# A change to a kernel

A Trainium2 kernel in raw Bass. Each change is traced through the code before it is run; then its result is given, and at the end why.

## The inputs

From the reference program:

~~~python
kernel_name = 'mk_gnn_resnorm_d1_gnn_r8_99b27d'
_drawn_inputs = setup_inputs
def setup_inputs(seed: int=0):
    np.random.seed(seed)
    _w = jnp.asarray
    def _rec_inputs():
        import jax
        import jax.numpy as jnp
        _gk = jax.random.key(seed)
        x = -0.0003713 + 1 * jax.random.normal(jax.random.fold_in(_gk, 1), (6250, 128), jnp.float32)
        _s = jax.random.randint(jax.random.fold_in(_gk, 2), (100000,), 0, 6250, jnp.int32)
        _d = jax.random.randint(jax.random.fold_in(_gk, 3), (100000,), 0, 6250, jnp.int32)
        _loop = jnp.arange(6250, dtype=jnp.int32)
        src = jnp.concatenate([_s, _d, _loop])
        dst = jnp.concatenate([_d, _s, _loop])
        _o = jnp.argsort(dst, stable=True)
        src = src[_o]
        dst = dst[_o]
        edge_attr_128 = 5.93493e-05 + 1.00006 * jax.random.normal(jax.random.fold_in(_gk, 11), (206250, 128), jnp.float32)
        return (x, src, dst, edge_attr_128)
    x, src, dst, edge_attr_128 = _rec_inputs()
    def _L0_gnn_setup():
        import jax, jax.numpy as jnp
        import numpy as np
        N_NODES = 12500
        N_EDGES = 75000
        HIDDEN = 128
        key = jax.random.key(seed)
        ks = jax.random.split(key, 12)
        s = 0.05
        x = jax.random.normal(ks[0], (N_NODES, HIDDEN), dtype=jnp.float32)
        edge_index = jax.random.randint(ks[1], (2, N_EDGES), 0, N_NODES, dtype=jnp.int64)
        edge_features = jax.random.normal(ks[2], (N_EDGES, HIDDEN), dtype=jnp.float32)
        global_feat = jax.random.normal(ks[3], (1, HIDDEN), dtype=jnp.float32)
        W_c = jax.random.normal(ks[4], (3 * HIDDEN, HIDDEN), dtype=jnp.float32) * s
        b_c = jnp.zeros((HIDDEN,), dtype=jnp.float32)
        W1 = jax.random.normal(ks[5], (HIDDEN, HIDDEN), dtype=jnp.float32) * s
        b1 = jnp.zeros((HIDDEN,), dtype=jnp.float32)
        W2 = jax.random.normal(ks[6], (HIDDEN, HIDDEN), dtype=jnp.float32) * s
        b2 = jnp.zeros((HIDDEN,), dtype=jnp.float32)
        W3 = jax.random.normal(ks[7], (HIDDEN, HIDDEN), dtype=jnp.float32) * s
        b3 = jnp.zeros((HIDDEN,), dtype=jnp.float32)
        return {'x': x, 'edge_index': edge_index, 'edge_features': edge_features, 'global_feat': global_feat, 'W_c': W_c, 'b_c': b_c, 'W1': W1, 'b1': b1, 'W2': W2, 'b2': b2, 'W3': W3, 'b3': b3}
    _L0_gnn_all = _L0_gnn_setup()
    _L0_gnn_in = {k: v for k, v in _L0_gnn_all.items() if k in ('global_feat', 'W_c', 'b_c', 'W1', 'b1', 'W2', 'b2', 'W3', 'b3')}
    del _L0_gnn_all
    return {'x': x, 'src': src, 'dst': dst, 'edge_attr_128': edge_attr_128, 'L0_gnn_global_feat': _L0_gnn_in['global_feat'], 'L0_gnn_W_c': _L0_gnn_in['W_c'], 'L0_gnn_b_c': _L0_gnn_in['b_c'], 'L0_gnn_W1': _L0_gnn_in['W1'], 'L0_gnn_b1': _L0_gnn_in['b1'], 'L0_gnn_W2': _L0_gnn_in['W2'], 'L0_gnn_b2': _L0_gnn_in['b2'], 'L0_gnn_W3': _L0_gnn_in['W3'], 'L0_gnn_b3': _L0_gnn_in['b3']}
def setup_inputs(seed=0):
    import zlib
    import numpy as np
    out = dict(_drawn_inputs(seed))
    spreads = {'L0_gnn_b_c': (0.0, 0.8),
     'L0_gnn_b1': (0.0, 0.8),
     'L0_gnn_b2': (0.0, 0.303),
     'L0_gnn_b3': (0.0, 0.1)}
    factors = {}
    for name, (base, spread) in spreads.items():
        noise = np.random.default_rng([zlib.crc32(name.encode()), seed]).standard_normal(out[name].shape)
        drawn = base * np.exp(spread * noise) if base else spread * noise
        out[name] = jnp.asarray(drawn.astype(out[name].dtype))
    for name, factor in factors.items():
        out[name] = (out[name] * factor).astype(out[name].dtype)
    return out
~~~

## The kernel

This version passes the check below. Parts that the changes do not touch are left out, as marked.

~~~python
import concourse.bass as bass
# ... lines 2 to 8 stand in the diff
    P = 128
    N, D = x.shape
    E = src.shape[0]
    TP = 128
    COLS = E // TP
    REST = E - COLS * TP
    TILES = COLS + 1
    ROWS = 3
    TPB = 2
    NBAT = TILES // TPB
    SLOTS = 120
    K = -(-N // P)
    KS = K + 1
    ROWF = D + 1
    BLK = ROWS * ROWF
    CB = 4
# ... lines 25 to 31 stand in the diff
    JB = -(-NBAT // STREAMS) * STREAMS
    TURNS = JB // STREAMS
    HALF = JB // 2
    GAP = ROWS
# ... lines 36 to 43 stand in the diff
    TSHIFT = 9
    assert TROWS == 1 << TSHIFT
    STEPS = -(-((E + K * (STREAMS * GAP + TROWS - 1)) // TROWS) // MS) * MS
    SURE = -(-(E + K * STREAMS * GAP) // TROWS)
    MOST = (E + K * (STREAMS * GAP + TROWS - 1)) // TROWS
    SPARE = 512
    SPT = 4
    SPARES = -(-(MOST - SURE) // SPT)
    END_GAP = GAP - 1 + QR
    FAR = (SPT * SPARES + 1) * TROWS
    JUNK = (MOST + 2) * TROWS + FAR + STREAMS * SPARE
    DROWS = JUNK + TROWS
    UNIT = 3
    RUNITS = ROWF // UNIT
    assert ROWF % UNIT == 0 and SLOTS * ROWS + ROWS <= SPARE and DROWS * RUNITS < 1 << 24 and STEPS <= 512
    NP_ = 125
# ... lines 60 to 69 left out
    with ctx:
        def sb(name, shape, dt=fp32):
            return ctx.enter_context(nc.sbuf_tensor(name, shape, dt))
        def sem(name):
            return ctx.enter_context(nc.semaphore(name))
        ident = sb("ident", [P, P + 1])
        tri = sb("tri", [P, P])
        tri16 = sb("tri16", [P, P], f16)
        ones16 = sb("ones16", [P, P], f16)
        tri_at16 = sb("tri_at16", [P, ODD + P], f16)
        ident2_16 = sb("ident2_16", [P, 2, K], f16)
        keys_k = sb("keys_k", [P, K], f16)
        block_no = sb("block_no", [P, P], f16)
        slot_no = sb("slot_no", [P, ROWS, SLOTS], f16)
        node_no = sb("node_no", [P, P], f16)
        tile_no = sb("tile_no", [P, STEPS], f16)
        part_row = sb("part_row", [P, 1])
        gap_rows = sb("gap_rows", [P, 1])
        far_rows = sb("far_rows", [P, 1])
        back_no = sb("back_no", [P, 1])
# ... lines 90 to 97 stand in the diff
        def carve(words, dt=fp32):
            a = arena[:, at[0]:at[0] + words]
            at[0] += words
            return a if dt == fp32 else a.bitcast(dt)
        ids_i = carve(TILES, i32)
        local1 = carve(TILES)
        key16 = carve(TILES // 2, f16)
        feat = carve(XS * CB * TPB * ROWF).rearrange("p (s t f) -> p s t f", s=XS, f=ROWF)
        perm = carve(4 * TPB * ROWS * SLOTS).rearrange("p (s t n) -> p s t n", s=4, t=TPB)
        rows = carve(STREAMS * BLK).rearrange("p (s n) -> p s n", s=STREAMS)
        border = carve(JB)
# ... lines 109 to 120 stand in the diff
        small = sb("small", [P, 12])
        small_i = sb("small_i", [P, 2], i32)
        small16 = sb("small16", [P, 1], f16)
# ... lines 124 to 128 left out
        spare_at = sb("spare_at", [P, SPARES], i32)
        end_now = sb("end_now", [P, 1], i32)
        spare_now = sb("spare_now", [P, 1], i32)
# ... lines 132 to 139 stand in the diff
        members = sb("members", [P, MS, QR * ROWF])
        mark = sb("mark", [P, 4, QR, P])
        staged = sb("staged", [P, 4, P])
# ... lines 143 to 157 left out
        ones = sb("ones", [1, P])
# ... lines 159 to 169 left out
        mv = sb("mv", [P, 2, CH, 2])
        var = sb("var", [P, 2, CH])
        logv = sb("logv", [P, 2, CH])
# ... lines 173 to 184 stand in the diff
        masks_set = sem("masks_set")
        tables16_set = sem("tables16_set")
        shifted = sem("shifted")
        keys_made = sem("keys_made")
        local_a = sem("local_a")
        local_made = sem("local_made")
        hot_counts_made = sem("hot_counts_made")
        hot_counted = sem("hot_counted")
# ... lines 193 to 199 stand in the diff
        boff1_made = sem("boff1_made")
        gaps_added = sem("gaps_added")
        scanned = sem("scanned")
# ... lines 203 to 205 left out
        base_a = sem("base_a")
# ... lines 207 to 209 left out
        rise_done = sem("rise_done")
        goto_a = sem("goto_a")
        starts_made = sem("starts_made")
        window_done = sem("window_done")
        window_made = sem("window_made")
        gap_at_made = sem("gap_at_made")
        diagonal_made = sem("diagonal_made")
        ends_done = sem("ends_done")
        ends_copied = sem("ends_copied")
        end_a = sem("end_a")
# ... lines 220 to 226 stand in the diff
        ends_zeroed = sem("ends_zeroed")
        spares_zeroed = sem("spares_zeroed")
        feats_loaded = [sem(f"feats_loaded{s}") for s in range(2)]
        rest_loaded = sem("rest_loaded")
        locals_set = sem("locals_set")
        hot_made = sem("hot_made")
        ranked = sem("ranked")
        picked_made = sem("picked_made")
        slot_made = sem("slot_made")
        perm_made = sem("perm_made")
        moved = sem("moved")
# ... lines 238 to 244 stand in the diff
        marked = sem("marked")
        apart_made = sem("apart_made")
        last_marked = sem("last_marked")
# ... lines 248 to 253 left out
        ones_set = sem("ones_set")
# ... lines 255 to 284 left out
        def wait(eng, s, value):
            if not isinstance(value, int) or value > 0:
                eng.wait_ge(s, value)
        def halves(a):
            return [a[:, h * HALF:(h + 1) * HALF] for h in range(2)]
        def chunk_batches(c):
            return min(CB, NBAT - c * CB)
        block = ctx.enter_context(nc.Block())
        @block.sync
        def _(sp):
# ... lines 295 to 304 left out
            sp.wait_ge(zeros_set, 1)
            sp.dma_start(buckets[MOST * TROWS:STEPS * TROWS, :].rearrange("(p r) f -> p (r f)", p=P),
                         zero_src[:, 0:(STEPS - MOST) * QR * ROWF]).then_inc(last_zeroed, 16)
            for s in range(XS, 2 * XS):
                sp.wait_ge(moved, (s + 1 - XS) * CB)
                load(s, s - XS, s // 2)
            with sp.Fori(2, BODIES) as i:
                for s in range(XS):
                    sp.wait_ge(moved, i * BODY + (s + 1 - XS) * CB)
                    load(i * XS + s, s, i * (XS // 2) + s // 2)
            for c in range(BODIES * XS, CHUNKS):
                sp.wait_ge(moved, (c + 1 - XS) * CB)
                if c < CHUNKS - 1:
                    load(c, c % XS, c // 2)
            s, n = c % XS, (NBAT - c * CB) * TPB - 1
            sp.wait_ge(feats_loaded[s % 2], c // 2 * 16)
# ... lines 321 to 327 stand in the diff
                sp.dma_start(members[:, m, :],
                             buckets[bass.ds(s * TROWS, TROWS), :].rearrange("(p r) f -> p (r f)", r=QR))\
                  .then_inc(members_loaded[m], 16)
# ... lines 331 to 335 left out
            with sp.Fori(1, STEPS // MS) as i:
                for m in range(MS):
                    sp.wait_ge(summed, i * MS + (m + 1 - MS))
                    load_members(i * MS + m, m)
            for c, (t0, nt) in enumerate(chunks):
                sp.wait_ge(normed, t0 + nt)
# ... lines 342 to 345 left out
            sp.wait_ge(out_sent, 32 * NCH)
        @block.gpsimd
        def _(pool):
# ... lines 349 to 368 stand in the diff
            pool.affine_select(out=ident[:, :], in_=ident[:, :], compare_op=ALU.not_equal, fill=1.0, base=-1,
                               pattern=[[1, P + 1]], channel_multiplier=-1).then_inc(masks_set, 1)
            pool.affine_select(out=gap_rows[:, :], in_=gap_rows[:, :], compare_op=ALU.not_equal,
# ... lines 372 to 395 stand in the diff
                pool.wait_ge(end_taken, i + 1)
                if not isinstance(i, int):
                    pool.nop(nofuse=True)
                pool.indirect_dma_start(
                    units, bass.IndirectOffsetOnAxis(ap=end_now[:, :], axis=0),
                    zero_src[:, 0:QR * ROWF], None).then_inc(ends_zeroed, 16)
            def spare_tiles(i):
                wait(pool, spares_zeroed, i * 16)
                pool.tensor_copy(spare_now[:, :], spare_at[:, bass.ds(i, 1)]).then_inc(spare_taken, 1)
# ... lines 405 to 407 left out
                pool.indirect_dma_start(
                    units, bass.IndirectOffsetOnAxis(ap=spare_now[:, :], axis=0),
                    zero_src[:, :], None).then_inc(spares_zeroed, 16)
            def scatter(g, c, s, b):
                o = s % 2 * CB + b
# ... lines 413 to 418 stand in the diff
                    units, bass.IndirectOffsetOnAxis(ap=index[0:SLOTS, s, b:b + 1], axis=0),
                    rows[0:SLOTS, o, :], None).then_inc(scattered[o], 16)
# ... lines 421 to 451 left out
            def normalise(c):
                t0, nt = chunks[c]
                pool.wait_ge(shift_ready, c + 1)
                for t in range(nt):
                    part = xn[:, (t0 + t) * D:(t0 + t + 1) * D]
# ... lines 457 to 461 left out
        def _(dve):
# ... lines 463 to 466 left out
            for h in range(2):
# ... lines 468 to 471 left out
                dve.tensor_copy(key16[0:TP, a:b], local1.bitcast(i32)[0:TP, a:b]).then_inc(keys_made, 1)
            def masks():
                dve.wait_ge(masks_set, 4)
                dve.wait_ge(ones_set, 9)
                eye = ident[:, 1:P + 1]
                dve.tensor_copy(tri16[:, :], tri[:, :]).then_inc(tables16_set, 1)
# ... lines 478 to 508 stand in the diff
            dve.wait_ge(gaps_added, 1)
            by_list, incl_by_list = (a[0:KS, :].rearrange("p (c s) -> p s c", s=STREAMS) for a in (count_f, incl_f))
            for o in range(STREAMS):
                wait(dve, scanned, o)
                dve.tensor_tensor_scan(incl_by_list[:, o, :], tmp_f[0:KS, 0:TURNS], by_list[:, o, :],
                                       0.0 if o == 0 else incl_by_list[:, o - 1, TURNS - 1:TURNS],
                                       ALU.mult, ALU.add).then_inc(scanned, 1)
            dve.wait_ge(scanned, STREAMS)
# ... lines 517 to 522 left out
            dve.tensor_copy(small16[0:KS, 0:1], small_i[0:KS, 0:1]).then_inc(tiles_made, 1)
            dve.wait_ge(base_done, 1)
            dve.tensor_copy(small[0:KS, 0:1], ps[0:KS, SMALL, 0:1]).then_inc(base_a, 1)
# ... lines 526 to 530 left out
            dve.tensor_scalar(gap_at[0:K, :], incl_f[0:K, JB - STREAMS:JB], small[0:K, 2:3], float(RUNITS),
                              ALU.add, ALU.mult).then_inc(gap_at_made, 1)
            dve.wait_ge(base_made, 2)
            dve.scalar_tensor_tensor(tmp_f[0:KS, :], incl_f[0:KS, :], small[0:KS, 1:2], count_f[0:KS, :],
                                     ALU.add, ALU.subtract).then_inc(places_a, 1)
            dve.tensor_copy(small[0:KS, 5:6], small_i[0:KS, 0:1]).then_inc(base_a, 1)
            dve.wait_ge(base_a, 2)
            dve.tensor_tensor(small[0:KS, 3:4], small[0:KS, 0:1], small[0:KS, 5:6], ALU.add).then_inc(base_a, 1)
            dve.tensor_tensor(small[0:KS, 4:5], small[0:KS, 2:3], incl_f[0:KS, JB - 1:JB], ALU.add).then_inc(base_a, 1)
            dve.wait_ge(base_a, 4)
            eye = ident[0:KS, 1:KS + 1]
            dve.tensor_scalar(diagonal[0:KS, 0, :], eye, small[0:KS, 3:4], float(TROWS), ALU.mult, ALU.mult)\
               .then_inc(diagonal_made, 1)
            dve.tensor_scalar(diagonal[0:KS, 1, :], eye, small[0:KS, 4:5], None, ALU.mult).then_inc(diagonal_made, 1)
# ... lines 545 to 571 stand in the diff
                dve.wait_ge(end_a, 1)
                dve.scalar_tensor_tensor(end_f[:, 1, :], tile_ends[:, 1, :], float(GAP - 1), end_f[:, 0, :],
                                         ALU.add, ALU.is_le).then_inc(end_b, 1)
                dve.tensor_scalar(spare_at[:, :], spare_no[:, :], tile_ends[:, 0, K - 1:K], float(RUNITS), ALU.add, ALU.mult)\
                   .then_inc(end_at_made, 1)
                dve.tensor_scalar(end_f[:, 0, :], end_f[:, 0, :], junk_no[:, :], None, ALU.subtract).then_inc(end_a, 1)
                dve.wait_ge(end_a, 2)
                dve.wait_ge(end_b, 1)
                dve.tensor_tensor(end_f[:, 0, :], end_f[:, 0, :], end_f[:, 1, :], ALU.mult).then_inc(end_c, 1)
# ... lines 581 to 593 stand in the diff
                wait(dve, slot_made, c)
                dve.tensor_tensor(picked[0:TP, 0:n, :],
                                  hotc[0:TP, s % 2, :, :, :].rearrange("p b t k -> p (b t) k")[:, 0:n, :],
# ... lines 597 to 599 left out
                wait(dve, perm_made, (c - 1) * (CB * TPB))
                dve.tensor_reduce(slot_f[0:TP, s % 2, 0:n], picked[0:TP, 0:n, :], AX.X, ALU.add).then_inc(slot_made, 1)
            def permutation(g, b, c, s):
                wait(dve, moved, g - 3)
                if b == 0:
                    dve.wait_ge(slot_made, c + 1)
                for t in range(TPB):
# ... lines 607 to 640 stand in the diff
                if b == 2 and (not last or c + 1 < CHUNKS):
# ... lines 642 to 661 stand in the diff
            dve.tensor_tensor(x3, x3, b3all[0:NP_, :].unsqueeze(1).to_broadcast([NP_, NT, D]), ALU.add)\
               .then_inc(xb_ready, 1)
            def mark_nodes(s, m, turn):
                dve.wait_ge(members_loaded[m], turn * 16 + 16)
                wait(dve, summed, s - 3)
                for r in range(QR - 1):
                    last = dve.tensor_scalar(mark[:, m % 4, r, :], node_no[:, :],
                                             members[:, m, r * ROWF + D:(r + 1) * ROWF], None, ALU.is_equal)
                last.then_inc(marked, 1)
# ... lines 671 to 675 left out
            def softplus(layer, c):
                n = chunks[c][1] * NP_
                dve.wait_ge(log_done[layer], c + 1)
                dve.scalar_tensor_tensor(act_h[:, layer, c % 2, 0:n], act_z[:, layer, c % 2, 0:n], 0.0,
                                         act_a[:, layer, c % 2, 0:n], ALU.max, ALU.add).then_inc(hidden[layer], 1)
            def residual(c):
                t0, nt = chunks[c]
                part = xn[:, t0 * D:(t0 + nt) * D]
# ... lines 684 to 699 left out
            def rstd(c):
# ... lines 701 to 713 left out
                dve.tensor_tensor(r, sq, r0, ALU.mult).then_inc(rstd_ready, 1)
# ... lines 715 to 723 left out
        def _(act):
# ... lines 725 to 729 left out
                act.dma_start(c_sb[:, :], v.rearrange("(k a) -> k a", a=1)).then_inc(weights_loaded, 16)
            act.dma_start(b3row[:, :], b3.rearrange("(a k) -> a k", a=1)).then_inc(weights_loaded, 16)
# ... lines 732 to 746 stand in the diff
            def set_locals(c, s):
                wait(act, moved, (c + 1 - XS) * CB)
                n = (CB if not isinstance(c, int) else chunk_batches(c)) * TPB
                if not isinstance(c, int):
                    act.nop(nofuse=True)
                act.activation(feat[0:TP, s, 0:n, D], local1[0:TP, bass.ds(c * (CB * TPB), n)], ACT.Copy)\
                   .then_inc(locals_set, 1)
# ... lines 754 to 768 stand in the diff
                        take(i * BODY + (s * CB + b), b, i * XS + s, s, i * (XS // 2) + s // 2)
            take_body(0)
# ... lines 771 to 775 left out
            act.activation(wcT[:, :, :], ps[:, 4, 0:2 * D], ACT.Copy).then_inc(turned_w_copied, 1)
            act.wait_ge(const_c_done, 1)
            act.activation(const_c[:, :], ps[:, 6, 0:1], ACT.Identity, bias=col_bc[:, :]).then_inc(const_c_ready, 1)
            act.wait_ge(b3_spread, 1)
            act.activation(b3all[:, :], ps[:, 7, 0:D], ACT.Copy).then_inc(b3_ready, 1)
            act.wait_ge(folded, 1)
            act.activation(wxa[:, :, :], ps[:, 5, 2 * D:4 * D], ACT.Copy).then_inc(folded_ready, 1)
            act.wait_ge(const_1_done, 1)
            act.activation(const_1[:, :], ps[:, 6, 1:2], ACT.Identity, bias=col_b1[:, :]).then_inc(const_1_ready, 1)
            act.wait_ge(const_1_ready, 1)
            def log1p_exp(layer, c):
# ... lines 787 to 791 left out
                bias = (const_1, col_b2)[layer]
# ... lines 793 to 810 left out
            def last_apart(s, m, turn):
                act.wait_ge(members_loaded[m], turn * 16 + 16)
                wait(act, last_marked, s - 1)
                act.activation(apart[:, m % 2, :], node_no[:, :], ACT.Abs, scale=-1.0,
                               bias=members[:, m, QR * ROWF - 1:QR * ROWF]).then_inc(apart_made, 1)
# ... lines 816 to 820 left out
            def act_step(s, m, turn):
                ends = isinstance(s, int)
# ... lines 823 to 847 left out
        def _(pe):
            pe.wait_ge(bucket_set, 2)
            for k in range(K):
                pe.wait_ge(hot_counts_made, k + 1)
                for h in range(2):
                    n = (HALF, NBAT - HALF)[h]
                    for t in range(TPB):
                        mm = pe.matmul(ps[0:K, CNT + h, 0:n], to_bucket[0:TP, K - 1 - k:2 * K - 1 - k],
                                       of_bucket[0:TP, k % 3, h * HALF * TPB:(h * HALF + n) * TPB]
# ... lines 857 to 871 stand in the diff
            pe.matmul(ps[0:KS, SMALL, 0:1], tri16[0:KS, 0:KS], small16[0:KS, 0:1], start=True, stop=True)\
# ... lines 873 to 887 stand in the diff
                pe.wait_ge(hot_made, c + 1)
                wait(pe, slot_made, c - 1)
                out_ = ps[0:TP, RANK + s % 2, 0:n].rearrange("p (b t k) -> p b t k", b=nb, t=TPB)
# ... lines 891 to 896 left out
                for b in range(0, nb, 2):
                    mm = pe.matmul(out_[:, b:b + 2, :, :], pair16[:, bass.ds(c * (CB // 2) + b // 2, 1)].to_broadcast([P, TP]),
                                   ident2_16[:, :, :].unsqueeze(2).to_broadcast([P, 2, TPB, K]), start=False,
                                   stop=(b + 2 == nb))
                mm.then_inc(ranked, 1)
            def move(g, b, c, s, turn, at):
                if b == 0:
                    pe.wait_ge(feats_loaded[s % 2], turn * 16 + 16)
# ... lines 905 to 907 left out
                wait(pe, rows_ready, g - 3)
                pe.wait_ge(perm_made, g * TPB + TPB)
                for r in range(ROWS):
                    for t in range(TPB):
                        mm = pe.matmul(ps[0:SLOTS, MOVED + b, r * ROWF:(r + 1) * ROWF],
                                       perm[0:TP, b, t, r * SLOTS:(r + 1) * SLOTS],
# ... lines 914 to 942 stand in the diff
                        for b in range(CB):
                            work(i * BODY + j * (2 * CB) + (s * CB + b), b, i * XS + j * 2 + s, s,
                                 i * (XS // 2) + j, j * 2 + s)
# ... lines 946 to 948 left out
            pe.wait_ge(index_ready, CHUNKS)
            pe.wait_ge(slot_made, CHUNKS)
            eye = ident[:, 1:P + 1]
            pe.wait_ge(weights_loaded, 16 * 9)
            for part in range(2):
                mm = pe.matmul(ps[:, 4, part * D:(part + 1) * D], wc[:, part, :], eye, start=True, stop=True)
            mm.then_inc(turned_w, 1)
            pe.matmul(ps[:, 6, 0:1], wc[:, 2, :], col_glob[:, :], start=True, stop=True).then_inc(const_c_done, 1)
            pe.matmul(ps[:, 7, 0:D], ones[:, :], b3row[:, :], start=True, stop=True).then_inc(b3_spread, 1)
            pe.wait_ge(turned_w_copied, 1)
            for part in range(2):
                mm = pe.matmul(ps[:, 5, (2 + part) * D:(3 + part) * D], wcT[:, part, :], w1[:, :],
# ... lines 961 to 967 left out
            def sum_members(s, m):
# ... lines 969 to 971 left out
                for r in range(QR):
                    mm = pe.matmul(ps[:, m, 0:P], members[:, m, r * ROWF:r * ROWF + D], mark[:, m % 4, r, :],
# ... lines 974 to 996 left out
            def linear3(c):
                pe.wait_ge(hidden[1], c + 1)
                wait(pe, resid_done, c - 1)
                for t in range(chunks[c][1]):
                    mm = pe.matmul(ps[0:NP_, LIN3 + c % 2, t * D:(t + 1) * D],
# ... lines 1002 to 1030 left out
~~~

## The check

Each version is built for the chip and then run in the instruction-level simulator with its race detector on. The run must end, and the outputs must be finite and agree with the reference within bounds. A version can fail by a data race, a semaphore race, a deadlock, NaN or inf, wrong values, a read of memory that it has not written, or a refusal by the build. The simulator fills memory that was never written with NaN and refuses most reads of bytes that still belong to an earlier tile.

## Change 1, to the kernel above

~~~diff
--- before.py
+++ after.py
@@ -2,7 +2,7 @@
 from concourse import mybir
 from contextlib import ExitStack
 def gnn_bucketed_edge_sum_mlp_layernorm(nc, x, xT, src, feats, glob, W_c, b_c, W1, b1, W2, b2, W3, b3, out):
-    fp32, f16, bf16, i32 = mybir.dt.float32, mybir.dt.float16, mybir.dt.bfloat16, mybir.dt.int32
+    fp32, f16, i32 = mybir.dt.float32, mybir.dt.float16, mybir.dt.int32
     ALU = mybir.AluOpType
     ACT = mybir.ActivationFunctionType
     AX = mybir.AxisListType
@@ -25,7 +25,7 @@
     XS = 4
     BODY = CB * XS
     RS = 8
-    RC = 2
+    AHEAD = RS + 3
     BODIES = (NBAT - 1) // BODY
     CHUNKS = -(-NBAT // CB)
     STREAMS = 2 * CB
@@ -36,8 +36,7 @@
     ODD = 64
     assert NBAT * TPB == TILES and NBAT - HALF <= HALF <= 512
     assert (TP * TPB + K * (ROWS - 1)) // ROWS <= SLOTS <= P and ROWS * ROWF <= 512
-    THIRD = {2: 256, 3: 171}[ROWS]
-    assert all((n + ROWS - 1) * THIRD >> 9 == -(-n // ROWS) for n in range(TP * TPB + 1))
+    assert ROWS == 3
     MS = 8
     QR = 4
     TROWS = QR * P
@@ -90,8 +89,10 @@
         junk_no = sb("junk_no", [P, 1])
         spare_no = sb("spare_no", [P, SPARES])
         ones32 = sb("ones32", [P, P])
-        differ = sb("differ", [P, KS])
-        arena_words = max(2 * TILES + TILES // 2 + XS * CB * TPB * ROWF + 4 * TPB * ROWS * SLOTS + STREAMS * BLK + 6 * JB + STEPS,
+        differ = sb("differ", [P, P])
+        before16 = sb("before16", [P, P], f16)
+        zero_col = sb("zero_col", [P, 1])
+        arena_words = max(2 * TILES + TILES // 2 + XS * CB * TPB * ROWF + 4 * TPB * ROWS * SLOTS + STREAMS * BLK + 5 * JB + STEPS,
                           N + 3 * 4 * 4 * NP_)
         arena = sb("arena", [P, arena_words + 64])
         at = [0]
@@ -109,12 +110,11 @@
         count_f = carve(JB)
         incl_f = carve(JB)
         tmp_f = carve(JB)
-        tmp_i = carve(JB, i32)
         whole16 = carve(JB // 2, f16)
         pair16 = carve(HALF // 2, f16)
         starts16 = carve(-(-STEPS // 2), f16)[:, 0:STEPS]
         assert at[0] <= arena_words + 64
-        goto3 = sb("goto3", [P, JB, 3], bf16)
+        goto16 = sb("goto16", [P, JB], f16)
         hotc = sb("hotc", [P, 2, CB, TPB, K], f16)
         of_bucket = sb("of_bucket", [P, 3, TILES], f16)
         to_bucket = sb("to_bucket", [P, 2 * K - 1], f16)
@@ -132,8 +132,7 @@
         window = sb("window", [1, STEPS], i32)
         slot_f = sb("slot_f", [P, 2, CB * TPB])
         picked = sb("picked", [P, CB * TPB, K])
-        reach = sb("reach", [P, RC, CB, P], bf16)
-        index_f = sb("index_f", [P, 2, CB])
+        reach = sb("reach", [P, RS, P], f16)
         index = sb("index", [P, XS, CB], i32)
         sums = sb("sums", [P, KS * P])
         zero_src = sums[:, 0:SPT * QR * ROWF]
@@ -173,12 +172,13 @@
         guess = sb("guess", [P, 2, CH])
         newt = sb("newt", [P, 2, 3, CH])
         ps = ctx.enter_context(nc.psum_tensor("ps", [P, 8, 512], fp32))
-        CNT, BOFF, RISE, SMALL, WINDOW = 0, 2, 4, 6, 7
+        CNT, BOFF, RISE, SMALL, PAIRS, WINDOW = 0, 2, 4, 6, 7, 3
         MOVED, RANK, GOTO = 0, 4, 6
         LIN1, LIN2, LIN3 = 2, 4, 6
         ids_loaded = sem("ids_loaded")
         pads_set = sem("pads_set")
         iota_set = sem("iota_set")
+        zero_made = sem("zero_made")
         zeros_set = sem("zeros_set")
         consts_set = sem("consts_set")
         bucket_set = sem("bucket_set")
@@ -193,7 +193,6 @@
         counts_a = sem("counts_a")
         counts_b = sem("counts_b")
         thirds_a = sem("thirds_a")
-        thirds_b = sem("thirds_b")
         whole_made = sem("whole_made")
         boff_done = sem("boff_done")
         border_made = sem("border_made")
@@ -220,7 +219,6 @@
         end_b = sem("end_b")
         end_c = sem("end_c")
         end_at_made = sem("end_at_made")
-        gaps_zeroed = sem("gaps_zeroed")
         last_zeroed = sem("last_zeroed")
         end_taken = sem("end_taken")
         spare_taken = sem("spare_taken")
@@ -238,7 +236,6 @@
         rows_ready = sem("rows_ready")
         reach_made = sem("reach_made")
         reach_used = sem("reach_used")
-        index_a = sem("index_a")
         index_ready = sem("index_ready")
         scattered = [sem(f"scattered{o}") for o in range(STREAMS)]
         members_loaded = [sem(f"members_loaded{s}") for s in range(MS)]
@@ -321,7 +318,7 @@
             sp.dma_start(feat[0:REST, s, n, 0:D], feats[COLS * TP:E, :]).then_inc(rest_loaded, 16)
             sp.dma_start(feat[0:TP, s, 0:n, 0:D], feats_v[:, COLS - n:COLS, :]).then_inc(feats_loaded[s % 2], 16)
             for o in range(STREAMS):
-                sp.wait_ge(scattered[o], (NBAT - o + STREAMS - 1) // STREAMS * 16)
+                sp.wait_ge(scattered[o], (NBAT - o + STREAMS - 1) // STREAMS * 16 + 16)
             sp.wait_ge(ends_zeroed, 16 * BODIES)
             sp.wait_ge(spares_zeroed, 16 * SPARES)
             def load_members(s, m):
@@ -349,20 +346,11 @@
             pool.iota(ids_i[:, COLS:TILES], [[0, 1]], base=K * P, channel_multiplier=0).then_inc(pads_set, 1)
             pool.iota(keys_k[:, :], [[1, K]], base=0, channel_multiplier=0,
                       allow_small_or_imprecise_dtypes=True).then_inc(iota_set, 1)
-            pool.memset(sums[:, :], 0.0).then_inc(zeros_set, 1)
-            pool.memset(ones16[:, :], 1.0).then_inc(ones_set, 1)
-            pool.memset(ones[:, :], 1.0).then_inc(ones_set, 1)
-            pool.memset(ones32[:, :], 1.0).then_inc(ones_set, 1)
-            pool.memset(goto3[:, :, :], 0.0).then_inc(ones_set, 1)
-            pool.memset(count_f[:, :], 0.0).then_inc(ones_set, 1)
-            pool.memset(tmp_f[:, :], 1.0).then_inc(ones_set, 1)
-            pool.memset(border[:, :], 0.0).then_inc(ones_set, 1)
-            pool.memset(tri_at16[:, :], 0.0).then_inc(ones_set, 1)
-            pool.memset(ident2_16[:, :, :], 0.0).then_inc(ones_set, 1)
+            pool.memset(zero_col[:, :], 0.0).then_inc(zero_made, 1)
             pool.memset(tri[:, :], 1.0).then_inc(consts_set, 1)
             pool.memset(ident[:, :], 0.0).then_inc(consts_set, 1)
             pool.memset(gap_rows[:, :], float(GAP)).then_inc(consts_set, 1)
-            pool.memset(far_rows[:, :], 0.0).then_inc(consts_set, 1)
+            pool.memset(far_rows[:, :], -0.5 * ROWS).then_inc(consts_set, 1)
             pool.wait_ge(consts_set, 4)
             pool.affine_select(out=tri[:, :], in_=tri[:, :], compare_op=ALU.is_gt, fill=0.0, base=0,
                                pattern=[[1, P]], channel_multiplier=-1).then_inc(masks_set, 1)
@@ -372,24 +360,32 @@
                                fill=float(SPARE), base=-K, pattern=[[0, 1]], channel_multiplier=1)\
                 .then_inc(masks_set, 1)
             pool.affine_select(out=far_rows[:, :], in_=far_rows[:, :], compare_op=ALU.not_equal,
-                               fill=float(FAR), base=-K, pattern=[[0, 1]], channel_multiplier=1)\
+                               fill=FAR - 0.5 * ROWS, base=-K, pattern=[[0, 1]], channel_multiplier=1)\
                 .then_inc(masks_set, 1)
             for t, pattern, base, mult in (
                     (block_no[:, :], [[1, P]], 0, 0), (slot_no[:, :, :], [[1, ROWS], [ROWS, SLOTS]], 1, 0),
                     (node_no[:, :], [[1, P]], 1, 0), (tile_no[:, :], [[1, STEPS]], 0, 0),
-                    (part_row[:, :], [[0, 1]], 0, ROWS), (back_no[:, :], [[0, 1]], -QR, -QR),
+                    (part_row[:, :], [[0, 1]], 0, ROWS * RUNITS), (back_no[:, :], [[0, 1]], -QR, -QR),
                     (junk_no[:, :], [[0, 1]], JUNK, QR),
                     (spare_no[:, :], [[SPT * TROWS, SPARES]], 0, SPT * QR)):
                 pool.iota(t, pattern, base=base, channel_multiplier=mult,
                           allow_small_or_imprecise_dtypes=True).then_inc(iota_set, 1)
+            pool.memset(ones16[:, :], 1.0).then_inc(ones_set, 1)
+            pool.memset(ones[:, :], 1.0).then_inc(ones_set, 1)
+            pool.memset(ones32[:, :], 1.0).then_inc(ones_set, 1)
+            pool.memset(before16[:, :], 0.0).then_inc(ones_set, 1)
+            pool.memset(count_f[:, :], 0.0).then_inc(ones_set, 1)
+            pool.memset(tmp_f[:, :], 1.0).then_inc(ones_set, 1)
+            pool.memset(differ[:, :], 0.0).then_inc(ones_set, 1)
+            pool.memset(tri_at16[:, :], 0.0).then_inc(ones_set, 1)
+            pool.memset(ident2_16[:, :, :], 0.0).then_inc(ones_set, 1)
             pool.wait_ge(zeros_set, 1)
             pool.wait_ge(gap_at_made, 1)
             for o in range(STREAMS):
                 pool.indirect_dma_start(
                     units, bass.IndirectOffsetOnAxis(ap=gap_at[0:K, o:o + 1], axis=0),
-                    zero_src[0:K, 0:(GAP if o < STREAMS - 1 else END_GAP) * ROWF], None).then_inc(gaps_zeroed, 16)
+                    zero_src[0:K, 0:(GAP if o < STREAMS - 1 else END_GAP) * ROWF], None).then_inc(scattered[o], 16)
             pool.wait_ge(last_zeroed, 16)
-            pool.wait_ge(gaps_zeroed, 16 * STREAMS)
             def end_of_bucket(i):
                 wait(pool, ends_zeroed, i * 16)
                 pool.tensor_copy(end_now[:, :], end_at[:, bass.ds(i, 1)]).then_inc(end_taken, 1)
@@ -413,6 +409,8 @@
                 if b == 0:
                     pool.wait_ge(index_ready, c + 1)
                 pool.wait_ge(rows_ready, g + 1)
+                if isinstance(g, int) and g < STREAMS:
+                    pool.wait_ge(scattered[o], 16)
                 if not isinstance(g, int):
                     pool.nop(nofuse=True)
                 pool.indirect_dma_start(
@@ -478,31 +476,47 @@
                 dve.tensor_copy(tri_at16[:, ODD:ODD + KS], tri[:, 0:KS]).then_inc(tables16_set, 1)
                 dve.tensor_copy(ident2_16[0:K, 0, :], eye[0:K, 0:K]).then_inc(tables16_set, 1)
                 dve.tensor_copy(ident2_16[ODD:ODD + K, 1, :], eye[ODD:ODD + K, ODD:ODD + K]).then_inc(tables16_set, 1)
-                dve.tensor_tensor(differ[:, :], eye[:, 0:KS], ident[:, 0:KS], ALU.subtract).then_inc(tables16_set, 1)
+                for at_ in (0, ODD):
+                    dve.tensor_copy(before16[:, at_:at_ + KS], tri[:, 0:KS]).then_inc(tables16_set, 1)
+                    dve.memset(before16[:, at_ + KS:at_ + KS + 1], float(P)).then_inc(tables16_set, 1)
+                    dve.tensor_tensor(differ[:, at_:at_ + KS + 1], eye[:, 0:KS + 1], ident[:, 0:KS + 1], ALU.subtract)\
+                       .then_inc(tables16_set, 1)
             def mark_bucket(k):
                 wait(dve, hot_counted, k - 2)
                 dve.tensor_scalar(of_bucket[0:TP, k % 3, :], key16[0:TP, :], float(k), None, ALU.is_equal)\
                    .then_inc(hot_counts_made, 1)
+            def hot(c, s):
+                n = TPB * (CB if not isinstance(c, int) else chunk_batches(c))
+                wait(dve, slot_made, c - 1)
+                dve.tensor_tensor(hotc[0:TP, s % 2, :, :, :].rearrange("p b t k -> p (b t) k")[:, 0:n, :],
+                                  keys_k[0:TP, :].unsqueeze(1).to_broadcast([TP, n, K]),
+                                  key16[0:TP, bass.ds(c * (CB * TPB), n)].unsqueeze(2).to_broadcast([TP, n, K]),
+                                  ALU.is_equal).then_inc(hot_made, 1)
             dve.wait_ge(keys_made, 2)
             for k in range(K):
                 mark_bucket(k)
-                if k == 3:
+                if k == K // 3:
                     masks()
-            dve.tensor_scalar(local1[0:TP, :], key16[0:TP, :], float(-P), 1.0, ALU.mult, ALU.add).then_inc(local_a, 1)
-            dve.wait_ge(local_a, 1)
-            dve.tensor_tensor(local1[0:TP, :], local1[0:TP, :], ids_i[0:TP, :], ALU.add).then_inc(local_a, 1)
+                if k == K // 2:
+                    dve.tensor_scalar(local1[0:TP, :], key16[0:TP, :], float(-P), 1.0, ALU.mult, ALU.add).then_inc(local_a, 1)
+                if k == K // 2 + 6:
+                    dve.wait_ge(local_a, 1)
+                    dve.tensor_tensor(local1[0:TP, :], local1[0:TP, :], ids_i[0:TP, :], ALU.add).then_inc(local_a, 1)
+                if k == K // 2 + 14:
+                    dve.wait_ge(iota_set, 1)
+                    hot(0, 0)
+                if k == K // 2 + 18:
+                    hot(1, 1)
             dve.wait_ge(hot_counted, K)
             dve.wait_ge(iota_set, 1)
             dve.wait_ge(ones_set, 9)
             dve.tensor_copy(count_f[0:K, 0:HALF], ps[0:K, CNT, 0:HALF]).then_inc(counts_a, 1)
             dve.wait_ge(counts_a, 1)
             dve.wait_ge(counts_b, 1)
-            dve.tensor_scalar(tmp_i[0:K, :], count_f[0:K, :], float(ROWS - 1), float(THIRD), ALU.add, ALU.mult)\
+            dve.tensor_scalar(whole16[0:K, :], count_f[0:K, :], 1.0 / ROWS, 1024.0 + 1.0 / ROWS, ALU.mult, ALU.add)\
                .then_inc(thirds_a, 1)
             dve.wait_ge(thirds_a, 1)
-            dve.tensor_single_scalar(tmp_i[0:K, :], tmp_i[0:K, :], 9, ALU.logical_shift_right).then_inc(thirds_b, 1)
-            dve.wait_ge(thirds_b, 1)
-            dve.tensor_copy(whole16[0:K, :], tmp_i[0:K, :]).then_inc(whole_made, 1)
+            dve.tensor_scalar(whole16[0:K, :], whole16[0:K, :], -1024.0, None, ALU.add).then_inc(whole_made, 1)
             dve.wait_ge(masks_set, 4)
             ends = count_f[0:KS, JB - STREAMS:JB]
             dve.tensor_scalar(ends, ends, gap_rows[0:KS, :], None, ALU.add).then_inc(gaps_added, 1)
@@ -545,27 +559,15 @@
             dve.wait_ge(iota_set, 9)
             dve.wait_ge(places_a, 1)
             dve.wait_ge(border_made, 2)
-            dve.scalar_tensor_tensor(count_f[0:KS, :], border[0:KS, :], float(-ROWS), tmp_f[0:KS, :],
+            dve.scalar_tensor_tensor(count_f[0:KS, :], border[0:KS, :], float(ROWS), tmp_f[0:KS, :],
                                      ALU.mult, ALU.add).then_inc(places_made, 1)
-            dve.wait_ge(base_a, 1)
-            dve.tensor_scalar(starts16[0:KS, :], tile_no[0:KS, :], small[0:KS, 0:1], None, ALU.is_ge)\
-               .then_inc(starts_made, 1)
-            for h in range(2):
-                rise = ps[0:KS, RISE + h, 0:HALF]
-                rest = halves(tmp_f)[h][0:KS, :]
-                hi, mid, lo = (goto3[0:KS, h * HALF:(h + 1) * HALF, j] for j in range(3))
+            for h, part in enumerate(halves(goto16)):
+                rise = ps[:, RISE + h, 0:HALF]
                 dve.wait_ge(rise_done, h + 1)
-                dve.tensor_copy(hi, rise).then_inc(goto_a, 1)
-                dve.wait_ge(goto_a, 4 * h + 1)
-                dve.tensor_tensor(rest, rise, hi, ALU.subtract).then_inc(goto_a, 1)
-                dve.wait_ge(goto_a, 4 * h + 2)
-                dve.tensor_copy(mid, rest).then_inc(goto_a, 1)
-                dve.wait_ge(goto_a, 4 * h + 3)
-                dve.tensor_tensor(lo, rest, mid, ALU.subtract).then_inc(goto_a, 1)
-            dve.wait_ge(goto_a, 8)
-            dve.wait_ge(window_done, 1)
-            dve.tensor_scalar(window[:, :], ps[0:1, WINDOW, 0:STEPS], -1.0, float(P), ALU.add, ALU.mult)\
-               .then_inc(window_made, 1)
+                dve.tensor_scalar(part, rise, 0.125, None, ALU.mult).then_inc(goto_a, 1)
+                dve.wait_ge(goto_a, 2 * h + 1)
+                dve.scalar_tensor_tensor(part[ODD:P, :], rise[ODD:P, :], 0.125, part[ODD:P, :], ALU.mult, ALU.subtract)\
+                   .then_inc(goto_a, 1)
             def ends_of_buckets():
                 dve.wait_ge(ends_copied, 1)
                 dve.tensor_scalar(end_f[:, 0, :], tile_ends[:, 0, :], back_no[:, :], None, ALU.add).then_inc(end_a, 1)
@@ -581,13 +583,6 @@
                 dve.wait_ge(end_c, 1)
                 dve.tensor_scalar(end_at[:, :], end_f[:, 0, :], junk_no[:, :], float(RUNITS), ALU.add, ALU.mult)\
                    .then_inc(end_at_made, 1)
-            def hot(c, s):
-                n = TPB * (CB if not isinstance(c, int) else chunk_batches(c))
-                wait(dve, slot_made, c - 1)
-                dve.tensor_tensor(hotc[0:TP, s % 2, :, :, :].rearrange("p b t k -> p (b t) k")[:, 0:n, :],
-                                  keys_k[0:TP, :].unsqueeze(1).to_broadcast([TP, n, K]),
-                                  key16[0:TP, bass.ds(c * (CB * TPB), n)].unsqueeze(2).to_broadcast([TP, n, K]),
-                                  ALU.is_equal).then_inc(hot_made, 1)
             def slots(c, s):
                 n = TPB * (CB if not isinstance(c, int) else chunk_batches(c))
                 dve.wait_ge(ranked, c + 1)
@@ -607,34 +602,13 @@
                     dve.tensor_scalar(perm[0:TP, b, t, :], slot_no[0:TP, :, :].rearrange("p r b -> p (r b)"),
                                       slot_f[0:TP, s % 2, b * TPB + t:b * TPB + t + 1], None, ALU.is_equal)\
                        .then_inc(perm_made, 1)
-            def reached(c, r):
-                wait(dve, reach_used, (c + 1 - RC) * CB)
-                dve.tensor_tensor(reach[:, r, :, 0:SLOTS], block_no[:, 0:SLOTS].unsqueeze(1).to_broadcast([P, CB, SLOTS]),
-                                  border[:, bass.ds(c * CB, CB)].unsqueeze(2).to_broadcast([P, CB, SLOTS]),
-                                  ALU.is_ge).then_inc(reach_made, 1)
-            def indices(c, s, turn):
-                n = CB if not isinstance(c, int) else chunk_batches(c)
-                dve.wait_ge(reach_used, c * CB + n)
-                dve.tensor_reduce(index_f[0:SLOTS, s % 2, 0:n],
-                                  ps[0:SLOTS, GOTO + s % 2, 0:n * 3].rearrange("p (b j) -> p b j", j=3),
-                                  AX.X, ALU.add).then_inc(index_a, 1)
-                for b in range(CB):
-                    wait(dve, scattered[s % 2 * CB + b], (turn - 1) * 16)
-                dve.wait_ge(index_a, c + 1)
-                dve.tensor_scalar(index[0:SLOTS, s, 0:n], index_f[0:SLOTS, s % 2, 0:n], part_row[0:SLOTS, :], float(RUNITS),
-                                  ALU.add, ALU.mult)\
-                   .then_inc(index_ready, 1)
-            dve.wait_ge(border_made, 2)
-            hot(0, 0)
-            hot(1, 1)
-            for c in range(2):
-                reached(c, c)
-            indices(0, 0, 0)
-            reached(2, 0)
             slots(0, 0)
             permutation(0, 0, 0, 0)
             permutation(1, 1, 0, 0)
-            def place(g, b, c, s, turn):
+            dve.wait_ge(base_a, 1)
+            dve.tensor_scalar(starts16[0:KS, :], tile_no[0:KS, :], small[0:KS, 0:1], None, ALU.is_ge)\
+               .then_inc(starts_made, 1)
+            def place(g, b, c, s):
                 last = isinstance(g, int)
                 if b == 0 and (not last or c + 2 < CHUNKS):
                     hot(c + 2, (s + 2) % XS)
@@ -642,20 +616,21 @@
                     slots(c + 1, (s + 1) % XS)
                 if not last or g + 2 < NBAT:
                     permutation(g + 2, (b + 2) % CB, c + (b + 2) // CB, (s + (b + 2) // CB) % XS)
-                if b == 1 and (not last or c + 3 < CHUNKS):
-                    reached(c + 3, (s + 3) % RC)
-                if b == CB - 1 and (not last or c + 1 < CHUNKS):
-                    indices(c + 1, (s + 1) % XS, turn + (s % 2 + 1) // 2)
             def place_body(i):
                 for s in range(XS):
                     for b in range(CB):
-                        place(i * BODY + (s * CB + b), b, i * XS + s, s, i * (XS // 2) + s // 2)
-            place_body(0)
+                        place(i * BODY + (s * CB + b), b, i * XS + s, s)
+            for g in range(BODY):
+                place(g, g % CB, g // CB, g // CB)
+                if g == 1:
+                    dve.wait_ge(window_done, 1)
+                    dve.tensor_scalar(window[:, :], ps[0:1, WINDOW, 0:STEPS], -1.0, float(P), ALU.add, ALU.mult)\
+                       .then_inc(window_made, 1)
             ends_of_buckets()
             with dve.Fori(1, BODIES - 1) as i:
                 place_body(i)
             for g in range((BODIES - 1) * BODY, NBAT):
-                place(g, g % CB, g // CB, g // CB % XS, g // STREAMS)
+                place(g, g % CB, g // CB, g // CB % XS)
             dve.wait_ge(x_loaded, 32)
             dve.wait_ge(b3_ready, 1)
             x3 = xn[:, :].rearrange("p (t f) -> p t f", f=D)
@@ -732,15 +707,35 @@
             xn_v = xn[:, :].rearrange("p (t f) -> p t f", f=D)
             for a, b in ((0, 112), (112, NP_)):
                 act.dma_start(xn_v[a:b, :, :], x_v[a:b, :, :]).then_inc(x_loaded, 16)
+            act.wait_ge(zero_made, 1)
+            act.activation(sums[:, :], zero_col[:, :].to_broadcast([P, KS * P]), ACT.Copy).then_inc(zeros_set, 1)
             act.wait_ge(hot_counted, K)
             act.wait_ge(ones_set, 9)
             act.activation(count_f[0:K, HALF:NBAT], ps[0:K, CNT + 1, 0:NBAT - HALF], ACT.Copy).then_inc(counts_b, 1)
             for h, part in enumerate(halves(border)):
                 act.wait_ge(boff_done, h + 1)
-                act.activation(part[0:KS, :], ps[0:KS, BOFF + h, 0:HALF], ACT.Copy).then_inc(border_made, 1)
+                act.activation(part[:, :], ps[:, BOFF + h, 0:HALF], ACT.Copy, scale=-1.0, bias=0.5).then_inc(border_made, 1)
             act.wait_ge(boff_done, 3)
-            act.activation(pair16[:, :], ps[:, WINDOW, 0:HALF], ACT.Identity, scale=float(ROWS), bias=1.0)\
+            act.activation(pair16[:, :], ps[:, PAIRS, 0:HALF], ACT.Identity, scale=float(ROWS), bias=1.0)\
                .then_inc(boff1_made, 1)
+            def reached(g, r):
+                wait(act, reach_used, g + 1 - RS)
+                if not isinstance(g, int):
+                    act.nop(nofuse=True)
+                act.activation(reach[:, r, 0:SLOTS], block_no[:, 0:SLOTS], ACT.Sign, bias=border[:, bass.ds(g, 1)])\
+                   .then_inc(reach_made, 1)
+            def indices(c, s, turn):
+                n = CB if not isinstance(c, int) else chunk_batches(c)
+                act.wait_ge(reach_used, c * CB + n)
+                if not isinstance(c, int) or c >= XS:
+                    for b in range(CB):
+                        act.wait_ge(scattered[s % 2 * CB + b], turn * 16)
+                act.activation(index[0:SLOTS, s, 0:n], ps[0:SLOTS, GOTO + s % 2, 0:n], ACT.Identity,
+                               scale=4.0 * RUNITS, bias=part_row[0:SLOTS, :]).then_inc(index_ready, 1)
+            act.wait_ge(border_made, 2)
+            act.wait_ge(iota_set, 9)
+            for g in range(RS):
+                reached(g, g % RS)
             act.wait_ge(ends_done, 1)
             act.activation(tile_ends[:, :, :].rearrange("p a k -> p (a k)"), ps[:, SMALL, 8:8 + 2 * KS], ACT.Copy)\
                .then_inc(ends_copied, 1)
@@ -754,15 +749,24 @@
             def take_rows(g, b, s, turn):
                 o = s % 2 * CB + b
                 act.wait_ge(moved, g + 1)
-                wait(act, scattered[o], turn * 16)
+                if not isinstance(turn, int) or turn:
+                    act.wait_ge(scattered[o], turn * 16 + 16)
                 act.activation(rows[0:SLOTS, o, :], ps[0:SLOTS, MOVED + b, 0:BLK], ACT.Copy).then_inc(rows_ready, 1)
             act.wait_ge(local_a, 2)
             for c in range(XS - 1):
                 set_locals(c, c)
+            for g in range(RS, AHEAD):
+                reached(g, g % RS)
+            indices(0, 0, 0)
             def take(g, b, c, s, turn):
-                if b == 0 and (not isinstance(c, int) or c + XS - 1 < CHUNKS):
+                ends = isinstance(g, int)
+                if b == 0 and (not ends or c + XS - 1 < CHUNKS):
                     set_locals(c + (XS - 1), (s + XS - 1) % XS)
+                if b == 1 and (not ends or c + 1 < CHUNKS):
+                    indices(c + 1, (s + 1) % XS, turn + (s % 2 + 1) // 2)
                 take_rows(g, b, s, turn)
+                if not ends or g + AHEAD < NBAT:
+                    reached(g + AHEAD, (s * CB + b + AHEAD) % RS)
             def take_body(i):
                 for s in range(XS):
                     for b in range(CB):
@@ -857,15 +861,15 @@
                                        .rearrange("p (j t) -> p j t", t=TPB)[:, :, t],
                                        start=(k == 0 and t == 0), stop=(k == K - 1 and t == TPB - 1))
                 mm.then_inc(hot_counted, 1)
-            pe.wait_ge(tables16_set, 5)
+            pe.wait_ge(tables16_set, 10)
             pe.wait_ge(ones_set, 9)
             pe.wait_ge(whole_made, 1)
             for h, part in enumerate(halves(whole16)):
-                pe.matmul(ps[0:KS, BOFF + h, 0:HALF], tri16[0:K, 0:KS], part[0:K, :], start=True, stop=True)\
+                pe.matmul(ps[:, BOFF + h, 0:HALF], before16[0:K, :], part[0:K, :], start=True, stop=True)\
                   .then_inc(boff_done, 1)
             for odd in range(2):
                 at_ = (1 - odd) * ODD
-                mm = pe.matmul(ps[:, WINDOW, 0:HALF], tri_at16[0:K, at_:at_ + P],
+                mm = pe.matmul(ps[:, PAIRS, 0:HALF], tri_at16[0:K, at_:at_ + P],
                                whole16[0:K, :].rearrange("p (j a) -> p j a", a=2)[:, :, odd], start=(odd == 0), stop=(odd == 1))
             mm.then_inc(boff_done, 1)
             pe.wait_ge(tiles_made, 1)
@@ -873,15 +877,11 @@
               .then_inc(base_done, 1)
             pe.wait_ge(places_made, 1)
             for h, part in enumerate(halves(count_f)):
-                pe.matmul(ps[0:KS, RISE + h, 0:HALF], differ[0:KS, :], part[0:KS, :], start=True, stop=True)\
+                pe.matmul(ps[:, RISE + h, 0:HALF], differ[0:KS, :], part[0:KS, :], start=True, stop=True)\
                   .then_inc(rise_done, 1)
             pe.wait_ge(diagonal_made, 2)
             pe.matmul(ps[:, SMALL, 8:8 + 2 * KS], ones32[0:KS, :], diagonal[0:KS, :, :].rearrange("p a k -> p (a k)"),
                       start=True, stop=True).then_inc(ends_done, 1)
-            pe.wait_ge(starts_made, 1)
-            pe.wait_ge(boff1_made, 1)
-            pe.matmul(ps[0:1, WINDOW, 0:STEPS], ones16[0:KS, 0:1], starts16[0:KS, :], start=True, stop=True)\
-              .then_inc(window_done, 1)
             def rank(c, s):
                 nb = CB if not isinstance(c, int) else chunk_batches(c)
                 n = nb * TPB * K
@@ -914,29 +914,36 @@
                                        feat[0:TP, bass.ds(at, 1), b * TPB + t, :].rearrange("p s f -> p (s f)"),
                                        start=(t == 0), stop=(t == TPB - 1))
                 mm.then_inc(moved, 1)
-            def goto(g, b, c, s):
+            def goto(g, b, c, s, r):
                 if b == 0:
-                    wait(pe, index_a, c - 1)
-                pe.wait_ge(reach_made, c + 1)
-                pe.matmul(ps[0:SLOTS, GOTO + s % 2, b * 3:(b + 1) * 3], reach[:, s % RC, b, 0:SLOTS],
-                          goto3[:, bass.ds(g, 1), :].rearrange("p g j -> p (g j)"), start=True, stop=True)\
+                    wait(pe, index_ready, c - 1)
+                pe.wait_ge(reach_made, g + 1)
+                pe.matmul(ps[0:SLOTS, GOTO + s % 2, b:b + 1], reach[:, r, 0:SLOTS],
+                          goto16[:, bass.ds(g, 1)], start=True, stop=True)\
                   .then_inc(reach_used, 1)
-            pe.wait_ge(goto_a, 8)
             pe.wait_ge(boff1_made, 1)
             pe.wait_ge(ends_copied, 1)
             rank(0, 0)
             rank(1, 1)
+            pe.wait_ge(goto_a, 4)
             for g in range(RS):
-                goto(g, g % CB, g // CB, g // CB)
+                goto(g, g % CB, g // CB, g // CB, g)
             def work(g, b, c, s, turn, at):
                 last = isinstance(g, int)
                 if b == 1 and (not last or c + 2 < CHUNKS):
                     rank(c + 2, s)
                 move(g, b, c, s, turn, at)
                 if not last or g + RS < NBAT:
-                    goto(g + RS, b, c + RS // CB, s)
+                    goto(g + RS, b, c + RS // CB, s, s * CB + b)
             for g in range(BODY):
+                if g == 3:
+                    pe.wait_ge(window_made, 1)
                 work(g, g % CB, g // CB, g // CB % 2, g // CB // 2, g // CB)
+                if g == 0:
+                    pe.wait_ge(starts_made, 1)
+                    pe.wait_ge(border_made, 2)
+                    pe.matmul(ps[0:1, WINDOW, 0:STEPS], ones16[0:KS, 0:1], starts16[0:KS, :], start=True, stop=True)\
+                      .then_inc(window_done, 1)
             with pe.Fori(1, BODIES - 1) as i:
                 with pe.Fori(0, XS // 2) as j:
                     for s in range(2):
~~~

### Trace

1. Hunks in order.
- `bf16`, `RC` and `THIRD` go; `AHEAD = RS + 3` = 11 comes.
- `differ` becomes [P, P]; `before16` and `zero_col` are new; `goto3` becomes `goto16`; `reach` becomes an 8-slot fp16 ring.
- PSUM: `PAIRS` = bank 7, `WINDOW` = bank 3.
- `gaps_zeroed` is folded into `scattered[o]`.
- GpSimd: memsets are reordered, and the `sums` memset moves to ScalarE.
- VectorE: new tables, `hot(0)` and `hot(1)` early, fp16 rounding for thirds, a new `goto16` split, `starts16` and `window` late.
- ScalarE gains `reached` and `indices`.
- TensorE: BOFF and RISE cover all partitions, the window matmul moves after `work(0)`, and `goto_a` is waited after two ranks.
Numbers: TILES 1612, NBAT 806, K 49, KS 50, JB 808, HALF 404, CHUNKS 202, BODIES 50.

2. Set-up counts. `tables16_set`: `tri16`, `tri_at16` and two `ident2_16` copies give 4, and the loop gives 2×3 = 6, so 10 matches `pe.wait_ge(tables16_set, 10)`. `ones_set`: the new list has nine memsets, with `before16` and `differ` among them, and `masks()` waits for 9 before writing those two. In `before16`, columns 0 to 50 and 64 to 114 are filled and the rest stay zero; `differ` is the same. The slice `ident[:, 0:KS+1]` stays inside 129 columns.

3. Is the fp16 rounding right? `n/3 + 1024 + 1/3` is written to fp16, whose spacing above 1024 is 1. n=0 gives 0.33→0; n=1 gives 0.67→1; n=3 gives 1.33→1; n=4 gives 1.67→2. That is ceil(n/3). The in-place subtraction waits for `thirds_a`.

4. Is `sums` zero before its use? ScalarE waits `zero_made`, writes, and increments `zeros_set`; the sync engine and GpSimd both wait `zeros_set` 1. Ordered.

5. `scattered[o]` now receives 16 from the gap DMA. For g < 8 GpSimd waits 16 before the first scatter, so the two increments do not overlap. `take_rows` waits `turn*16 + 16` from turn 1: gap plus `turn` scatters. `indices` for c=4 has turn 1 + (3%2+1)//2 = 2, so it waits 32: gap plus the scatter of chunk 0, the previous user of index slot 0. The final wait adds 16. These agree.

6. `reach` ring. `reached(g)` waits `reach_used` ≥ g−7, which is the `goto` of g−8, the previous user of that slot. The prologue fills 0 to 7, then 8 to 10 after `ends_copied`. At take g, reach g+11 needs `goto` g+3, issued at `work(g-5)` or in the prologue. For g=0 it is prologue `goto` 3. No cycle. `indices(0)` needs `reach_used` 4, also in the prologue. `goto` of chunk 2, in `work(0)`, waits `index_ready` 1, which `indices(0)` gives before any take. Chunk 3, in `work(4)`, needs 2, which take 1 gives after take 0 has seen `moved` 1. Progress holds.

7. Window in bank 3. Its matmul follows `work(0)` and waits `border_made` 2, so ScalarE's read of BOFF+1 (bank 3) is finished. `work(3)`, which writes MOVED+3 = bank 3, waits `window_made` 1. VectorE reads the window at g==1, having already produced the permutations needed by `work(0)`; `starts_made` precedes that. No circle.

8. Banks 6 and 7 for `goto`: SMALL is drained by `ends_copied`, PAIRS by `boff1_made`, both waited. Afterwards `goto` at b==0 waits `index_ready` c−1, so chunk c−2's index read of the same bank is done.

9. Banks 4 and 5. RISE = 4, so the rise matmuls write banks 4 and 5, columns 0 to 403. VectorE reads each bank twice: the full `tensor_scalar(part, rise, ...)`, then the `scalar_tensor_tensor` over `rise[ODD:P, :]`, giving `goto_a` = 4 in all. RANK is also 4: `out_ = ps[0:TP, RANK + s % 2, 0:n]`, so `rank(0, 0)` writes bank 4 and `rank(1, 1)` bank 5, with n = 4·2·49 = 392 columns. The old code put `pe.wait_ge(goto_a, 8)` ahead of both ranks. The new order is `boff1_made`, `ends_copied`, `rank(0, 0)`, `rank(1, 1)`, and only then `pe.wait_ge(goto_a, 4)`.

10. Does another wait close this? In `rank`, `hot_made` c+1 formerly implied `goto_a` 8, because `hot(0, 0)` stood after it on VectorE. Now `hot(0, 0)` runs at k = 38 and `hot(1, 1)` at k = 42, long before the rise. `wait(pe, slot_made, c - 1)` is empty for c = 0 and 1. `boff1_made` comes from ScalarE before the rise. `ends_copied` follows `ends_done`, which needs `diagonal_made` 2, and VectorE issues the diagonal ops before `places_made` and the RISE reads. ScalarE's path to `ends_copied` waits on `border_made`, `iota_set` and `boff_done`, none of them after a RISE read. So nothing printed orders the reads of banks 4 and 5 before the ranks. A few lines inside `rank` are left out; they are unchanged by the diff.

11. Does time separate them anyway? After `rise_done` 2, TensorE has one 100-column matmul and ScalarE one short copy before `rank(0, 0)`. VectorE has several 404-column passes over PSUM, one after the other, so overlap is likely. The Trainium skill's page on PSUM says two engines on one bank and quadrant at once raise a collision with no arbitration, and that protection must go by bank and quadrant. Here even the addresses coincide: ranks can replace rise values before VectorE has read them.

12. Remaining places: `take_rows` and `set_locals` keep their `moved` waits; `place` lost only the calls that moved to ScalarE. `goto16` itself is read by TensorE after `goto_a` 4, so that operand is ordered.

13. Weighing: queues, counts and rings close. The one open place is the reuse of banks 4 and 5 by the first two ranks, unordered against VectorE's four RISE reads. Wrong indices could follow, but the unordered access comes first. The forecast is a data race on PSUM between TensorE and VectorE.

Verdict before the run: it fails with a data race (chance of passing: 7 in 100).

### Result

The version failed with a data race.

~~~text
PsumBankConflict: PSUM bank conflict (core 0): PE WRITE(ps) and the earlier DVE READ(ps) both use PSUM bank 4, partitions 0-31, and nothing orders them: the earlier instruction is DVE instruction #96 and engine PE is only synchronized with DVE instructions through #95.
Prior Instruction I-1370 : DVE TensorScalarPtr wait:S[rise_done]>=1 out=[dt.float16@goto16_set:[[808, 128], [1, 404]]] in=[dt.float32@ps_set+2048:[[4096, 128], [1, 404]], 0.125] op0=AluOpType.mult reverse0=False op1=AluOpType.bypass reverse1=False apply_transpose=False is_tensor_scalar_addr=False is_scalar_tensor_tensor=False is_tensor_tensor_scan=False negate_second_output=False  update:S[goto_a]++1
Current Instruction I-3684 :  PE Matmult wait:S[hot_made]>=1 out=[dt.float32@ps_set+2048:[[4096, 128], [1, 392]]] in=[dt.float16@hotc_set:[[784, 128], [1, 392]], dt.float16@tri16_set:[[128, 128], [1, 128]]] start_tensor_calc=True stop_tensor_calc=False tile_size=(128, 128) tile_position=(0, 0) 
~~~

## Trying a fix

Steps 9 and 10 found it. I-3684 is the first matmul of `rank(0, 0)`, writing bank 4; DVE #96, I-1370, is the first `tensor_scalar(part, rise, ...)`. Its `hot_made` >= 1 now comes from the early `hot(0, 0)`. `goto_a` 4 must precede both ranks, which reuse banks 4 and 5.

~~~diff
--- before.py
+++ after.py
@@ -924,7 +924,7 @@
             pe.wait_ge(boff1_made, 1)
             pe.wait_ge(ends_copied, 1)
+            pe.wait_ge(goto_a, 4)
             rank(0, 0)
             rank(1, 1)
-            pe.wait_ge(goto_a, 4)
             for g in range(RS):
                 goto(g, g % CB, g // CB, g // CB, g)
~~~

All four reads of RISE and RISE+1 increment `goto_a`, so the moved wait orders them before either rank writes banks 4 and 5. No cycle arises: those reads need `rise_done` 2, which TensorE gives earlier, and VectorE waits for `ranked` only afterwards. No count or space changes. Banks 0 to 3, 6 and 7 have their own waits. The remaining risk is a second fault in the new fp16 index path or in the merged gap counts. Chance of passing: 86 in 100.

The patched version passed the check.

The run confirms that the moved wait closes the race in the simulator; the patched version was not run on a chip. It cures the fault with slightly more order than needed. "`goto_a` 4 must precede both ranks" is too strong: `rank(0, 0)` needs only `goto_a` 2, since both reads of bank 4 are then done. The patch gives up running the first two ranks ahead of the rise reads; the early `hot` calls stay.

## Why change 1 failed

The deciding rule is on the Trainium skill's PSUM page: two engines that touch one bank and quadrant must be ordered, whatever addresses they use. Before the change these banks were protected twice, by `pe.wait_ge(goto_a, 8)` above the ranks and by `hot(0, 0)` standing after the rise reads on VectorE.

A chip is exposed too (not run): the page says colliding reads return wrong data, and a rank that lands first overwrites rise values outright.

The trace in hindsight. The forecast before the first run was right. Steps 9 and 10 decided it and hold: the shared banks, then the search through the other waits for another order.

Step 10 left open some unprinted lines of `rank`; the message closes that doubt, since PE is synchronised with DVE only through #95. Step 11's "overlap is likely" is a guess about timing that neither run measures. The passing run of the patched version supports steps 2 to 8 in the simulator only, and brought no second fault to light.

To carry over. When a producer such as `hot` is hoisted and a wait such as `goto_a` is moved below its neighbours, list every PSUM bank the wait also guarded, by number and not by name, and check that each bank's next access from another engine in the same quadrant, read or write, is still ordered after the last one.
